# A change to a kernel

A Trainium2 kernel in raw Bass. Each change is traced through the code before it is run; then its result is given, and at the end why.

## The inputs

From the reference program:

~~~python
kernel_name = 'mk_decoder_preln_d1_seqx_r8_062bf8'
~~~

The reference program's inputs, by name, type and shape:

~~~text
x: float32 [32, 128, 128]
ctx_2048: float32 [32, 128, 256]
mask_BxS2_fk1: float32 [32, 128]
L0_attn_w_qs: float32 [128, 1024]
L0_attn_w_ks: float32 [128, 1024]
L0_attn_w_vs: float32 [128, 1024]
L0_attn_w_rel_pos_k: float32 [192, 1024]
L0_attn_rel_embed_bias: float32 [1, 8, 1, 128]
L0_attn_rel_pos_bias: float32 [1, 8, 1, 128]
L0_attn_w_out: float32 [1024, 128]
L0_attn_b_out: float32 [128]
L0_xattn_W_src: float32 [256, 256]
L0_xattn_b_src: float32 [256]
L0_xattn_W_tgt: float32 [128, 128]
L0_xattn_b_tgt: float32 [128]
L0_xattn_W_out: float32 [128, 256]
L0_xattn_b_out: float32 [128]
L0_ffn_Wqkv: float32 [6, 128, 3072]
L0_ffn_q_scale: float32 [6, 64]
L0_ffn_k_scale: float32 [6, 64]
L0_ffn_Wo: float32 [6, 1024, 128]
L0_ffn_ln_g: float32 [6, 128]
L0_ffn_ln_b: float32 [6, 128]
L0_ffn_W1: float32 [6, 128, 682]
L0_ffn_b1: float32 [6, 682]
L0_ffn_W2: float32 [6, 341, 128]
L0_ffn_b2: float32 [6, 128]
~~~

## The kernel

This version passes the check below. Parts that the changes do not touch are left out, as marked.

~~~python
import math
import numpy as np
import concourse.bass as bass
import concourse.mybir as mybir
from concourse.alu_op_type import AluOpType as ALU
from contextlib import ExitStack
F32 = mybir.dt.float32
BF16 = mybir.dt.bfloat16
F32R = mybir.dt.float32r
ACT = mybir.ActivationFunctionType
X_AXIS = mybir.AxisListType.X
B, T, D = 32, 128, 128
# ... lines 13 to 17 left out
LAYERS, HL, DL = 6, 16, 64
# ... lines 19 to 21 left out
G = 4
UNITS = B * HL // G
QUAD = 4
QUADS = B // QUAD
NQ = QUAD * T
FF_CHUNKS = [(0, 128), (128, 128), (256, FF - 256)]
OUT_CHUNKS = INNER // 128
EPS = 1e-5
# ... lines 30 to 33 left out
def positional_features():
# ... lines 35 to 43 left out
    mean = np.linspace(T / n, float(T), n, dtype=f)[None, :]
    conc = (mean / f(stddev)) ** 2
    rate = mean / f(stddev ** 2)
# ... lines 47 to 69 left out
    k = f(1.0) / scale
    return np.ascontiguousarray(np.stack([cos * q, cos * k, sin * q * sign, sin * k * sign], 1).astype(f))
def band_mask():
    i, j = np.arange(T)[:, None], np.arange(T)[None, :]
    return np.where((j <= i) & (j >= i - WINDOW), 0.0, MASKED).astype(np.float32)
def head_rows():
    return (np.arange(D)[:, None] // DX == np.arange(HX)[None, :]).astype(np.float32)
CONSTANTS = {
# ... lines 78 to 86 stand in the diff
        for k in range(period):
            emit(k, i, lambda d: True)
    for i in range(bodies - peeled_last, bodies):
        for k in range(period):
# ... lines 91 to 96 stand in the diff
          W_src, b_src, W_tgt, b_tgt, W_outx, b_outx,
          Wqkv, q_scale, k_scale, Wo, ln_g, ln_b, W1, b1, W2, b2,
          pos_feats, rotary, band, head_rows_in, eye, out):
    ctx = ExitStack()
    with ctx:
        def sb(name, shape, dt=F32):
            return ctx.enter_context(nc.sbuf_tensor(name, shape, dt))
# ... lines 104 to 107 left out
        ident = sb("ident", [128, 128])
# ... lines 109 to 111 left out
        mean_w = sb("mean_w", [128, 128])
        neg_half = sb("neg_half", [128, 2 * G])
        x_all = sb("x_all", [128, B, D])
        zT = sb("zT", [128, B, T])
# ... lines 116 to 121 left out
        own_crossed = sb("own_crossed", [128, 2, 4, 2 * G, DL])
        own = own_crossed[:, 0]
        crossed = own_crossed[:, 1]
        wqkv_raw = own_crossed[:, :, :, :, :].rearrange("p a b h n -> p (a b h n)")[:, 0:3 * INNER]
# ... lines 126 to 138 left out
        def wait_apart(eng, semaphore, value):
            eng.wait_ge(semaphore, value)
            eng.sem_inc(passed[id(eng)], 1)
# ... lines 142 to 158 left out
        mrow = sb1("mrow", [128, B, T])
        mcol = sb1("mcol", [128, B])
# ... lines 161 to 176 left out
        mask_raw = sbs("mask_raw", [B, T])
# ... lines 178 to 180 left out
        W0_LOADS = [
# ... lines 182 to 196 left out
            (ident[:, :], eye), (band_f[:, :], band),
        ]
        def setup_tensor(pe):
# ... lines 200 to 209 left out
            for h in range(H0):
                bank = banks[n[0] % 2]
                group(*[(bank[:, 128 * j:128 * j + 128], w[:, h * DK:(h + 1) * DK], ident[:, :], True, True, True)
# ... lines 213 to 226 left out
            group(*[(bank[:, (2 * c + o) * 128:(2 * c + o) * 128 + 128], src_raw[:, o, c * 128:(c + 1) * 128],
                     ident[:, :], True, True, True) for c in range(2) for o in range(2)])
            bank = banks[n[0] % 2]
            group((bank[:, 0:128], tgt_raw[:, :], ident[:, :], True, True, True),
                  (bank[:, 128:256], outx_raw[:, 0:128], ident[:, :], True, True, True),
                  (bank[:, 256:384], outx_raw[:, 128:256], ident[:, :], True, True, True),
                  (bank[:, 384:384 + B], mask_raw[:, :], ident[0:B, 0:B], True, True, True))
        def setup_vector(dve):
# ... lines 235 to 242 left out
            nc.vector.tensor_copy(ident_bf[:, :], ident[:, :]).then_inc(const_cast, 1)
            nc.vector.tensor_copy(band_bf[:, :, :], band_f[:, :].unsqueeze(1).to_broadcast([128, 2, T])).then_inc(const_cast, 1)
            for h in range(H0):
# ... lines 246 to 251 left out
                nc.vector.tensor_copy(pb_rep[:, :], pbias[:, h:h + 1].to_broadcast([128, 128])).then_inc(setup_cp, 1)
                bank = banks[n[0] % 2]
                take(lambda: nc.vector.tensor_scalar(A_w[:, h, :], bank[:, 0:128], SCORE_SCALE0, None, ALU.mult),
# ... lines 255 to 257 left out
                take(lambda: nc.vector.tensor_scalar(C_w[:, h, :], bank[:, 0:NR], SCORE_SCALE0, None, ALU.mult),
# ... lines 259 to 262 left out
            take(lambda: nc.vector.tensor_copy(tgtT[:, :], bank[:, 0:128]),
                 lambda: nc.vector.tensor_copy(outxT[:, :, :], bank[:, 128:384].rearrange("p (c n) -> p c n", c=2)),
                 lambda: nc.vector.tensor_copy(mcol[:, :], bank[:, 384:384 + B]))
# ... lines 266 to 320 left out
        def part1_sync(sp):
            def emit(k, i, on):
# ... lines 323 to 337 left out
            pipeline(sp, B, 2, 0, emit, peeled=2)
# ... lines 339 to 341 left out
        def part1_tensor(pe):
            def emit(k, i, on):
# ... lines 344 to 346 left out
                if on(0):
# ... lines 348 to 352 left out
                    nc.tensor.transpose(SMALL_T, xh[:, i0, :], ident[:, :]).then_inc(S1["xhT_mm"], 1)
                if on(1):
# ... lines 355 to 359 left out
                    for c in range(2):
                        last = nc.tensor.transpose(CTX_T[:, c * 128:c * 128 + 128], ctx_sb[:, i1, c * 128:c * 128 + 128], ident[:, :])
# ... lines 362 to 371 left out
                if on(3):
# ... lines 373 to 379 left out
                    nc.tensor.transpose(SMALL_T, zh[:, :], ident[:, :]).then_inc(S1["zT_mm"], 1)
# ... lines 381 to 400 left out
                if on(2):
                    pe.wait_ge(S1["exp2"], u2 + 1)
                    pe.wait_ge(S1["summed2"], u2 + 1)
                    for h in range(HX):
                        last = nc.tensor.transpose(W1b[h // HALF][:, h % HALF * 128:h % HALF * 128 + 128], p2[:, i2, h, :], ident[:, :])
# ... lines 406 to 411 left out
                if on(1):
# ... lines 413 to 415 left out
                    for h in range(H0):
                        last = nc.tensor.transpose(W1b[h // HALF][:, h % HALF * 128:h % HALF * 128 + 128], sc[:, i1, h, :], ident[:, :])
# ... lines 418 to 435 left out
                if on(2):
# ... lines 437 to 441 left out
                    nc.tensor.transpose(SMALL_T, upd[:, :], ident[:, :]).then_inc(S1["updT_mm"], 1)
# ... lines 443 to 449 left out
                if on(1):
# ... lines 451 to 454 left out
                    nc.tensor.transpose(SMALL_T, xh2[:, i1, :], ident[:, :]).then_inc(S1["xh2T_mm"], 1)
# ... lines 456 to 472 left out
            pipeline(pe, B, 2, 3, emit, peeled=2)
        def part1_scalar(act):
            def emit(k, i, on):
# ... lines 476 to 533 left out
            pipeline(act, B, 2, 3, emit, peeled=2)
        def part1_vector(dve):
            def batch(u):
                return bass.ds(u, 1)
            def norm_stats(src, st, mv, which, u):
                nc.vector.bn_stats(st, src).then_inc(S1["stats" + which], 1)
                wait_apart(dve, S1["stats" + which], u + 1)
                nc.vector.bn_aggr(mv, st).then_inc(S1["mean" + which], 1)
            def first_norm(u, j, again):
# ... lines 543 to 547 left out
                nc.vector.tensor_scalar(xh[:, j, :], xin, mv1[:, j, 0:1], rs1[:, j, :], ALU.subtract, ALU.mult).then_inc(S1["xh"], 1)
            def emit(k, i, on):
# ... lines 550 to 552 left out
                def pos_pair(pr):
                    dve.wait_ge(S1["pos_mm"], 4 * u0 + pr + 1)
                    nc.vector.tensor_tensor(pos_sb[:, 2 * pr:2 * pr + 2, :].rearrange("p h n -> p (h n)"), POS_PS[pr][:, 0:2 * NR],
                                            pos_c[:, 2 * pr:2 * pr + 2, :].rearrange("p h n -> p (h n)"), ALU.add).then_inc(S1["pos"], 1)
                def sum_scores(j):
                    part = sc[:, i0, HALF * j:HALF * (j + 1), :].rearrange("p h n -> p (h n)")
                    return nc.vector.tensor_tensor(part, W0[j][:, :], part, ALU.add)
                if on(2):
# ... lines 561 to 564 left out
                    for j in range(2):
                        last = nc.vector.tensor_tensor(p2[:, i2, HALF * j:HALF * (j + 1), :], W1b[j][:, :].rearrange("p (h n) -> p h n", h=HALF),
                                                       madd[:, :].unsqueeze(1).to_broadcast([128, HALF, T]), ALU.add)
# ... lines 568 to 573 left out
                    nc.vector.tensor_scalar(nmax2[:, i2, :], r2max[:, :], SCORE_SCALEX, None, ALU.mult).then_inc(S1["nmax2"], 1)
# ... lines 575 to 584 left out
                if on(0):
# ... lines 586 to 589 left out
                    for j in range(2):
                        last = nc.vector.tensor_tensor(GT[:, i0, HALF * j:HALF * (j + 1), :], W0[j][:, :].rearrange("p (h n) -> p h n", h=HALF),
                                                       u_b[:, HALF * j:HALF * (j + 1)].unsqueeze(2).to_broadcast([128, HALF, T]), ALU.add)
                    last.then_inc(S1["G"], 1)
                if on(1):
# ... lines 595 to 598 left out
                    nc.vector.scalar_tensor_tensor(kT[:, :], KQ_PS, bk[:, :], mr, ALU.add, ALU.mult).then_inc(S1["kv"], 1)
# ... lines 600 to 603 left out
                    nc.vector.tensor_tensor(vdst, V_PS.rearrange("p (h n) -> p h n", h=HX), bv_row[:, :].rearrange("p (h n) -> p h n", h=HX), ALU.add).then_inc(S1["v2b"], 1)
                    nc.vector.tensor_scalar(madd[:, :], mr, 0.0, MASKED, ALU.is_equal, ALU.mult).then_inc(S1["madd"], 1)
                    dve.wait_ge(S1["v2b"], u1 + 1)
                    nc.vector.tensor_scalar(vdst, vdst, mcol[:, batch(u1)], None, ALU.mult).then_inc(S1["v2"], 1)
                if on(-1):
                    first_norm(u0 + 1, (k + 1) % 2, reused(first, k, -1, 2))
                if on(2):
# ... lines 611 to 616 left out
                    nc.vector.tensor_tensor(upd[:, :].rearrange("p (h n) -> p h n", h=HX), o2[:, :, 0:DX],
                                            r2[:, :].unsqueeze(2).to_broadcast([128, HX, DX]), ALU.mult).then_inc(S1["upd"], 1)
                if on(1):
# ... lines 620 to 623 left out
                    nc.vector.tensor_tensor(x1[:, i1, :], O_PS, xb[:, i1, :], ALU.add).then_inc(S1["x1"], 1)
# ... lines 625 to 630 left out
                if on(1):
# ... lines 632 to 634 left out
                    nc.vector.tensor_scalar(xh2[:, i1, :], x1[:, i1, :], mv2[:, i1, 0:1], rs2[:, i1, :], ALU.subtract, ALU.mult).then_inc(S1["xh2"], 1)
                if on(0):
                    sum_scores(1).then_inc(S1["summed"], 1)
                if on(1):
# ... lines 639 to 641 left out
                    nc.vector.scalar_tensor_tensor(q2T[:, :], KQ_PS, btgt[:, :], mr, ALU.add, ALU.mult).then_inc(S1["q2T"], 1)
                if on(2):
# ... lines 644 to 646 left out
                    nc.vector.tensor_tensor(xout, O_PS, x1b[:, i2, :], ALU.add).then_inc(S1["x2"], 1)
# ... lines 648 to 652 left out
                if on(2):
# ... lines 654 to 656 left out
                    nc.vector.tensor_scalar(zh[:, :], xout, mv3[:, i2, 0:1], rs3[:, i2, :], ALU.subtract, ALU.mult).then_inc(S1["zh"], 1)
            first_norm(0, 0, False)
            pipeline(dve, B, 2, 2, emit, peeled=2, peeled_last=1)
        r2max = sb1("r2max", [128, HX])
        def part1_pool(pool):
            def rstd(mv, rs, which, u):
                wait_apart(pool, S1["mean" + which], u + 1)
                nc.gpsimd.tensor_scalar(rs, mv[:, 1:2], EPS, 0.0, ALU.add, ALU.add).then_inc(S1["shift" + which], 1)
                pool.wait_ge(S1["shift" + which], u + 1)
                nc.gpsimd.tensor_tensor(rs, rs, neg_half[:, 0:1], ALU.pow).then_inc(S1["rstd" + which], 1)
            def first_norm(u, j):
                rstd(mv1[:, j, :], rs1[:, j, :], "1", u)
            def emit(k, i, on):
# ... lines 670 to 672 left out
                if on(1):
                    pool.wait_ge(S1["rinv"], u1 + 1)
                    nc.gpsimd.tensor_tensor(sc[:, i1, :, :], sc[:, i1, :, :], rinv[:, i1, :].unsqueeze(2).to_broadcast([128, H0, T]), ALU.mult).then_inc(S1["pn"], 1)
                    nc.gpsimd.tensor_tensor(xb[:, i1, :], x_all[:, bass.ds(u1, 1), :].rearrange("p a n -> p (a n)"), bo0_row[:, :], ALU.add).then_inc(S1["xb"], 1)
# ... lines 677 to 679 left out
                    nc.gpsimd.tensor_tensor(kexp[:, :, :], kT[:, :].unsqueeze(1).to_broadcast([128, HX, T]),
                                            heads[:, :].unsqueeze(2).to_broadcast([128, HX, T]), ALU.mult).then_inc(S1["kexp"], 1)
                if on(-1):
                    first_norm(u0 + 1, (k + 1) % 2)
                if on(1):
                    rstd(mv2[:, i1, :], rs2[:, i1, :], "2", u1)
                    nc.gpsimd.tensor_tensor(x1b[:, i1, :], x1[:, i1, :], box_row[:, :], ALU.add).then_inc(S1["x1b"], 1)
                if on(2):
                    rstd(mv3[:, i2, :], rs3[:, i2, :], "3", u2)
            first_norm(0, 0)
            pipeline(pool, B, 2, 2, emit, peeled=2, peeled_last=1)
# ... lines 691 to 696 left out
        vecs = sb("vecs", [128, 3])
# ... lines 698 to 702 left out
        sq = sb("sq", [128, 2, 2 * G, DL])
# ... lines 704 to 716 left out
        xs4 = sb("xs4", [128, 2, QUAD, T])
        xc = sb("xc", [128, 2, NQ])
        xsq = sb("xsq", [128, 2, NQ])
        var_sb = sb("var_sb", [128, QUAD])
        rstd_rep = sb("rstd_rep", [128, QUAD, T])
        xn0 = sb("xn0", [128, NQ])
        xn_f = sb("xn_f", [128, NQ])
        xn_hi = sb("xn_hi", [128, 2, NQ], F32R)
        xn_lo = sb("xn_lo", [128, 2, NQ], F32R)
        xn = (xn_hi, xn_lo)
# ... lines 727 to 729 left out
        res = sb("res", [128, 2, QUAD, D])
        L = {n: sem("l_" + n) for n in (
            "w_attn w_ffn wqkv_hi wqkv_split w1_hi w1_split tab xs_hi xs proj_qk proj square ssum clamp rn own_crossed rot0 rot v T1 qkT S mx nm exp T2 pT PV ri o OT oT WO res").split()}
        Fm = {n: sem("f_" + n) for n in (
            "xs4 mean_mm xc sq var_mm var rstd rstd_rep rstd_mm xn0 xn_f xn_hi xn ga gelu u y_mm res").split()}
# ... lines 735 to 737 left out
        ATTN_LOADS, FFN_LOADS = 4, 10
# ... lines 739 to 743 left out
        def layer_loads(sp):
            def load_attention(l):
                if not isinstance(l, int):
                    wait_apart(sp, L["proj"], l * UNITS)
                    wait_apart(sp, L["rot0"], l * UNITS)
                    wait_apart(sp, L["tab"], l)
                    wait_apart(sp, L["WO"], l * B)
                lay = bass.ds(l, 1)
                sp.dma_start(wqkv_raw, Wqkv[lay].rearrange("a p n -> p (a n)")).then_inc(L["w_attn"], 16)
                sp.dma_start(wo[:, :, :], Wo[lay].rearrange("a (c p) n -> p (a c) n", p=128)).then_inc(L["w_attn"], 16)
                sp.dma_start(qk_scl[:, 0, :], q_scale[lay].rearrange("a n -> (a n)").partition_broadcast(128)).then_inc(L["w_attn"], 16)
                sp.dma_start(qk_scl[:, 1, :], k_scale[lay].rearrange("a n -> (a n)").partition_broadcast(128)).then_inc(L["w_attn"], 16)
            def load_ffn(l):
                lay = bass.ds(l, 1)
                if not isinstance(l, int):
                    wait_apart(sp, Fm["res"], l * QUADS)
                sp.dma_start(w1_raw[:, :], W1[lay].rearrange("a p n -> p (a n)")).then_inc(L["w_ffn"], 16)
                sp.dma_start(w2[:, 0:2, :], W2[lay, 0:256].rearrange("a (c p) n -> p (a c) n", p=128)).then_inc(L["w_ffn"], 16)
                sp.dma_start(w2[0:FF - 256, 2, :], W2[lay, 256:FF].rearrange("a p n -> p (a n)")).then_inc(L["w_ffn"], 16)
                for j, v in enumerate((ln_g, ln_b, b2)):
                    sp.dma_start(vecs[:, j:j + 1], v[lay].rearrange("a p -> p a")).then_inc(L["w_ffn"], 16)
                for half in range(2):
                    sp.dma_start(b1c[:, half, 0:2], b1[lay, half * FF:half * FF + 256].rearrange("a (c p) -> p (a c)", p=128)).then_inc(L["w_ffn"], 16)
                    sp.dma_start(b1c[0:FF - 256, half, 2:3], b1[lay, half * FF + 256:(half + 1) * FF].rearrange("a p -> p a")).then_inc(L["w_ffn"], 16)
            return load_attention, load_ffn
        def split_product(out_ap, lhsT, rhs):
# ... lines 770 to 776 stand in the diff
                def n(d):
                    return U + first + (k - d)
                if on(0):
                    bt = k // UB % 2
                    if k % UB == 0:
                        pe.wait_ge(L["xs"], NB + batch_of(i, k, 0) + 1)
                    if reused(first, k, 0, 2):
                        pe.wait_ge(L["own_crossed"], n(0) - 1)
# ... lines 785 to 787 left out
                if on(3):
# ... lines 789 to 791 left out
                    for c in range(4):
                        last = nc.tensor.transpose(qkT_ps[:, c * T:(c + 1) * T], rot[:, (k - 3) % 4, 2 * c:2 * c + 2, :].rearrange("p h n -> p (h n)"), ident[:, :])
                    last.then_inc(L["T1"], 1)
                if on(7):
# ... lines 796 to 798 left out
                    if on(9) and (k - 9) % UB == UB - 1:
                        pe.wait_ge(L["res"], NB + batch_of(i, k, 9) + 1)
                    for c in range(2):
                        last = nc.tensor.transpose(oT_ps[:, c * T:(c + 1) * T], o_sb[:, (k - 7) % 2, 2 * c:2 * c + 2, :].rearrange("p h n -> p (h n)"), ident[:, :])
# ... lines 803 to 820 left out
                if on(5):
# ... lines 822 to 824 left out
                    for h in range(G):
                        last = nc.tensor.transpose(pT_ps[:, h * T:(h + 1) * T], p[:, (k - 5) % 2, h, :], ident[:, :])
# ... lines 827 to 836 left out
                if on(8) and (k - 8) % UB == UB - 1:
                    pe.wait_ge(L["oT"], n(8) + 1)
                    if on(7):
                        pe.wait_ge(L["oT"], n(7) + 1)
                    for c in range(OUT_CHUNKS):
                        slot = (k - 8 - (UB - 1) + c // 2) % 8
                        last = nc.tensor.matmul(y_ps, wo[:, c, :], oT[:, slot, c % 2 * T:(c % 2 + 1) * T], start=(c == 0), stop=(c == OUT_CHUNKS - 1))
# ... lines 844 to 853 stand in the diff
                def n(d):
                    return U + first + (k - d)
                if on(3):
                    act.wait_ge(L["T1"], n(3) + 1)
                    if reused(first, k, 3, 2):
                        act.wait_ge(L["S"], n(3) - 1)
                    nc.scalar.activation(qkT[:, (k - 3) % 2, :, :].rearrange("p c n -> p (c n)"), qkT_ps[:, :], ACT.Copy).then_inc(L["qkT"], 1)
                if on(7):
                    act.wait_ge(L["OT"], n(7) + 1)
                    nc.scalar.activation(oT[:, (k - 7) % 8, :], oT_ps, ACT.Copy).then_inc(L["oT"], 1)
                if on(0):
                    act.wait_ge(L["proj_qk"], n(0) + 1)
                    if reused(first, k, 0, 2):
                        act.wait_ge(L["ssum"], n(0) - 1)
                    nc.scalar.activation(sq[:, k % 2, :, :].rearrange("p h n -> p (h n)"), banks[k % 2][:, :], ACT.Square).then_inc(L["square"], 1)
                if on(0):
                    act.wait_ge(L["proj"], n(0) + 1)
                    if reused(first, k, 0, 8):
                        act.wait_ge(L["PV"], n(0) - 7)
                    nc.scalar.activation(v_sb[:, k % 8, :, 0:DL], v_ps.rearrange("p (h n) -> p h n", h=G), ACT.Copy).then_inc(L["v"], 1)
                if on(4):
                    act.wait_ge(L["nm"], n(4) + 1)
                    if reused(first, k, 4, 2):
                        act.wait_ge(L["T2"], n(4) - 1)
                    for h in range(G):
# ... lines 879 to 889 stand in the diff
                hi, lo = (x[:, j, :] for x in xs)
                nc.vector.tensor_copy(hi[0:64, :], z[0:64, :])
                nc.vector.tensor_copy(hi[64:128, 1:T], z[64:128, 0:T - 1]).then_inc(L["xs_hi"], 1)
                dve.wait_ge(L["xs_hi"], NB + b + 1)
                nc.vector.tensor_tensor(lo[0:64, :], z[0:64, :], hi[0:64, :].bitcast(F32), ALU.subtract)
                nc.vector.tensor_tensor(lo[64:128, 1:T], z[64:128, 0:T - 1], hi[64:128, 1:T].bitcast(F32), ALU.subtract).then_inc(L["xs"], 1)
            def emit(k, i, on):
                first = 8 * i
                def n(d):
                    return U + first + (k - d)
                if on(1):
# ... lines 901 to 905 left out
                    nc.vector.tensor_tensor(own[:, j4, :, :].rearrange("p (a h) n -> p a h n", a=2), qk,
                                            rot_tab[:, 0:2, :].unsqueeze(2).to_broadcast([128, 2, G, DL]), ALU.mult)
                    nc.vector.tensor_tensor(crossed[:, j4, :, :].rearrange("p (a h) n -> p a h n", a=2), qk,
                                            rot_tab[:, 2:4, :].unsqueeze(2).to_broadcast([128, 2, G, DL]), ALU.mult).then_inc(L["own_crossed"], 1)
                    if reused(first, k, 1, 2):
                        dve.wait_ge(L["clamp"], n(1) - 1)
                    nc.vector.tensor_reduce(ss[:, j, :], sq[:, j, :, :], X_AXIS, ALU.add).then_inc(L["ssum"], 1)
                if on(4):
# ... lines 914 to 919 left out
                    nc.vector.tensor_tensor(nm[:, j, :, :], mx[:, j, :, :].rearrange("p o h -> p h o"),
                                            rn[:, (k - 4) % 8, 0:G].rearrange("p (h o) -> p h o", o=2), ALU.mult).then_inc(L["nm"], 1)
# ... lines 922 to 926 left out
                if on(6):
# ... lines 928 to 934 left out
                    nc.vector.tensor_tensor(o_sb[:, j, :, :], pv[:, :, 0:DL], ri[:, j, :].unsqueeze(2).to_broadcast([128, G, DL]), ALU.mult).then_inc(L["o"], 1)
                if on(8) and (k - 8) % UB == UB - 1:
# ... lines 937 to 939 left out
                    nc.vector.tensor_tensor(zb, y_ps, zb, ALU.add).then_inc(L["res"], 1)
                if on(-2) and (k + 2) % UB == 0:
                    if reused(first, k, -2, 2 * UB):
                        dve.wait_ge(L["proj"], n(-2) - UB)
                    shifted_batch(batch_of(i, k, -2), (k + 2) // UB % 2)
            dve.wait_ge(L["w_attn"], 16 * ATTN_LOADS * (l + 1))
            for a in range(2):
                last = nc.vector.tensor_tensor(rot_tab[:, 2 * a:2 * a + 2, :], rot_base[:, 2 * a:2 * a + 2, :], qk_scl[:, :, :], ALU.mult)
# ... lines 948 to 954 stand in the diff
                first = 8 * i
                def n(d):
                    return U + first + (k - d)
                j, j4 = k % 2, k % 4
                wait_apart(pool, L["ssum"], n(0) + 1)
                nc.gpsimd.tensor_scalar(ssc[:, j, :], ss[:, j, :], 1e-24, 0.0, ALU.max, ALU.add).then_inc(L["clamp"], 1)
                pool.wait_ge(L["clamp"], n(0) + 1)
                if reused(first, k, 0, 8):
                    pool.wait_ge(L["exp"], n(0) - 7)
                nc.gpsimd.tensor_tensor(rn[:, k % 8, :], ssc[:, j, :], neg_half[:, 0:2 * G], ALU.pow).then_inc(L["rn"], 1)
                pool.wait_ge(L["own_crossed"], n(0) + 1)
# ... lines 966 to 968 left out
                nc.gpsimd.tensor_tensor(rot[:, j4, :, 0:hl], own[:, j4, :, 0:hl], crossed[:, j4, :, hl:DL], ALU.add)
                nc.gpsimd.tensor_tensor(rot[:, j4, :, hl:DL], own[:, j4, :, hl:DL], crossed[:, j4, :, 0:hl], ALU.add).then_inc(L["rot0"], 1)
                pool.wait_ge(L["rn"], n(0) + 1)
                pool.wait_ge(L["rot0"], n(0) + 1)
                nc.gpsimd.tensor_tensor(rot[:, j4, G:2 * G, :], rot[:, j4, G:2 * G, :],
                                        rn[:, k % 8, G:2 * G].unsqueeze(2).to_broadcast([128, G, DL]), ALU.mult).then_inc(L["rot"], 1)
            pipeline(pool, UNITS, 8, 0, emit)
        mean_ps, var_ps, yf_ps = banks[0], banks[1], banks[7]
        def ffn_tensor(pe, l):
            Q = l * QUADS
            def emit(k, i, on):
                first = 2 * i
                def n(d):
                    return Q + first + (k - d)
                def gate_value(c):
                    turn = 3 * n(2) + c
                    g_ps, a_ps = gate_banks(c, k)
                    c0, m = FF_CHUNKS[c]
                    if not (isinstance(first, int) and 3 * (first + k - 2) + c < 2):
                        pe.wait_ge(Fm["u"], turn - 1)
                    xq = [x[:, k % 2, :] for x in xn]
# ... lines 990 to 1015 stand in the diff
                    pe.wait_ge(Fm["u"], 3 * n(3) + 3)
                    for c, (c0, m) in enumerate(FF_CHUNKS):
                        last = nc.tensor.matmul(yf_ps[:, :], w2[0:m, c, :], uf[0:m, (k - 3) % 2, c, :], start=(c == 0), stop=(c == 2))
# ... lines 1019 to 1027 stand in the diff
        def ffn_scalar(act, l):
            Q = l * QUADS
            def emit(k, i, on):
                first = 2 * i
# ... lines 1032 to 1041 stand in the diff
                        act.wait_ge(Fm["ga"], turn + 1)
                        g_ps, _ = gate_banks(c, k)
                        t = (3 * (k % 2) + c) % 2
# ... lines 1045 to 1052 stand in the diff
                first = 2 * i
# ... lines 1054 to 1081 stand in the diff
                    dve.wait_ge(Fm["y_mm"], n(3) + 1)
                    zb = zT[:, bass.ds((first + (k - 3)) * QUAD, QUAD), :].rearrange("p a n -> p (a n)")
# ... lines 1084 to 1089 stand in the diff
                c0, m = FF_CHUNKS[c]
                t = (3 * (k % 2) + c) % 2
                _, a_ps = gate_banks(c, k)
# ... lines 1093 to 1103 stand in the diff
            raw = wqkv_raw[:, cols]
            hi, lo = (w[:, :, :].rearrange("p a n -> p (a n)")[:, cols] for w in wqkv)
            nc.gpsimd.tensor_copy(hi, raw).then_inc(L["wqkv_hi"], 1)
            pool.wait_ge(L["wqkv_hi"], l * QUADS + e + 1)
            nc.gpsimd.tensor_tensor(lo, raw, hi.bitcast(F32), ALU.subtract).then_inc(L["wqkv_split"], 1)
        def ffn_pool(pool, l, has_next):
            Q = l * QUADS
            wait_apart(pool, L["w_ffn"], 16 * FFN_LOADS * (l + 1))
            nc.gpsimd.tensor_copy(w1_hi[:, :], w1_raw[:, :]).then_inc(L["w1_hi"], 1)
            pool.wait_ge(L["w1_hi"], l + 1)
            nc.gpsimd.tensor_tensor(w1_lo[:, :], w1_raw[:, :], w1_hi[:, :].bitcast(F32), ALU.subtract).then_inc(L["w1_split"], 1)
            if has_next:
                pool.wait_ge(L["w_attn"], 16 * ATTN_LOADS * (l + 2))
            def emit(k, i, on):
                first = 2 * i
                pool.wait_ge(Fm["var"], Q + first + k + 1)
                nc.gpsimd.tensor_tensor(var_sb[:, :], var_sb[:, :], neg_half[:, 0:QUAD], ALU.pow).then_inc(Fm["rstd"], 1)
                if has_next:
                    split_wqkv(pool, l + 1, first + k)
            pipeline(pool, QUADS, 2, 0, emit, peeled=2)
        def final_scalar(act):
            def emit(k, i, on):
                first = 2 * i
                if reused(first, k, 0, 2):
                    act.wait_ge(O["T_mm"], first + k - 1)
                nc.scalar.activation(zq[:, k % 2, :], zT[:, bass.ds((first + k) * QUAD, QUAD), :].rearrange("p a n -> p (a n)"), ACT.Copy).then_inc(O["copied"], 1)
            act.wait_ge(Fm["res"], LAYERS * QUADS)
            pipeline(act, QUADS, 2, 0, emit, peeled=2)
        def final_tensor(pe):
            def emit(k, i, on):
# ... lines 1134 to 1137 left out
                for a in range(QUAD):
                    last = nc.tensor.transpose(banks[k % 2][:, a * 128:(a + 1) * 128], zq[:, k % 2, a * 128:(a + 1) * 128], ident[:, :])
                last.then_inc(O["T_mm"], 1)
            pipeline(pe, QUADS, 2, 0, emit, peeled=2)
        def final_vector(dve):
            def emit(k, i, on):
# ... lines 1144 to 1147 left out
                nc.vector.tensor_tensor(res[:, k % 2, :, :].rearrange("p a n -> p (a n)"), banks[k % 2][:, :],
                                        x_all[:, bass.ds((first + k) * QUAD, QUAD), :].rearrange("p a n -> p (a n)"), ALU.add).then_inc(O["added"], 1)
            pipeline(dve, QUADS, 2, 0, emit, peeled=2)
        def final_sync(sp):
            def emit(k, i, on):
                first = 2 * i
                wait_apart(sp, O["added"], first + k + 1)
                sp.dma_start(out[bass.ds((first + k) * QUAD, QUAD)].rearrange("b t d -> t b d"), res[:, k % 2, :, :]).then_inc(O_stored[k % 2], 16)
            pipeline(sp, QUADS, 2, 0, emit, peeled=2)
            for stored in O_stored:
                sp.wait_ge(stored, 16 * QUADS // 2)
# ... lines 1159 to 1178 left out
            final_sync(sp)
        @block.tensor
        def _(pe):
            setup_tensor(pe)
            pe.wait_ge(setup_ev, SETUP_RESULTS)
            part1_tensor(pe)
            pe.wait_ge(S1["zT"], B)
# ... lines 1186 to 1193 stand in the diff
            nc.vector.memset(mean_w[:, :], 1.0 / D).then_inc(const_set, 1)
            setup_vector(dve)
            dve.wait_ge(setup_ev, SETUP_RESULTS)
            nc.vector.memset(v2[:, :, :, DX:DX + 1], 1.0).then_inc(ones_set, 1)
            dve.wait_ge(ones_set, 1)
            dve.wait_ge(loaded_x, 64)
            part1_vector(dve)
            dve.wait_ge(S1["zT"], B)
            nc.vector.nop().then_inc(part1_done, 1)
            dve.wait_ge(part1_done, 4)
            nc.vector.memset(v_sb[:, :, :, DL:DL + 1], 1.0).then_inc(ones_set, 1)
            nc.vector.memset(xs4[64:128, :, :, 0:1], 0.0).then_inc(zeroed, 1)
            dve.wait_ge(ones_set, 2)
            dve.wait_ge(zeroed, 1)
            for x in xs:
                nc.vector.tensor_copy(x[64:128, :, 0:1], xs4[64:128, :, 0, 0:1]).then_inc(zeroed, 1)
# ... lines 1210 to 1217 stand in the diff
            act.wait_ge(setup_ev, SETUP_RESULTS)
            part1_scalar(act)
            act.wait_ge(S1["zT"], B)
# ... lines 1221 to 1228 stand in the diff
            nc.gpsimd.memset(neg_half[:, :], -0.5).then_inc(half_set, 1)
            pool.wait_ge(half_set, 1)
            wait_apart(pool, L["w_attn"], 16 * ATTN_LOADS)
            for e in range(QUADS):
                split_wqkv(pool, 0, e)
            pool.wait_ge(setup_ev, SETUP_RESULTS)
            pool.wait_ge(loaded_x, 64)
            part1_pool(pool)
            pool.wait_ge(S1["zT"], B)
# ... lines 1238 to 1249 left out
def kernel(**inputs):
# ... lines 1251 to 1258 left out
    args.append(nc.dram_tensor("out_0", (B, T, D), F32, kind="ExternalOutput").ap())
# ... lines 1260 to 1262 left out
~~~

## The check

Each version is built for the chip and then run in the instruction-level simulator with its race detector on. The run must end, and the outputs must be finite and agree with the reference within bounds. A version can fail by a data race, a semaphore race, a deadlock, NaN or inf, wrong values, a read of memory that it has not written, or a refusal by the build. The simulator fills memory that was never written with NaN and refuses most reads of bytes that still belong to an earlier tile.

## Change 1, to the kernel above

~~~diff
--- before.py
+++ after.py
@@ -78,9 +78,9 @@
     "pos_feats": positional_features, "rotary": rotary_tables, "band": band_mask, "head_rows": head_rows,
     "eye": lambda: np.eye(128, dtype=np.float32),
 }
-def pipeline(eng, units, period, max_skew, emit, peeled=1, peeled_last=0):
+def pipeline(eng, units, period, max_skew, emit, peeled=1, peeled_last=0, done=0, beside=None):
     bodies = units // period
-    for i in range(peeled):
+    for i in range(done, peeled):
         for k in range(period):
             emit(k, i, lambda d, i=i, k=k: 0 <= i * period + k - d < units)
     with eng.Fori(peeled, bodies - peeled_last) as i:
@@ -91,6 +91,8 @@
             emit(k, i, lambda d, i=i, k=k: i * period + k - d < units)
     for k in range(max_skew):
         emit(k, bodies, lambda d, k=k: k - d < 0)
+        if beside:
+            beside(k)
 def reused(first, k, d, depth):
     return not (isinstance(first, int) and first + k - d < depth)
 def build(nc, x, ctx_in, mask, w_qs, w_ks, w_vs, w_rel, emb_bias, pos_bias, w_out0, b_out0,
@@ -770,7 +772,7 @@
             nc.tensor.matmul(out_ap, lhsT[1], rhs[0], start=True, stop=False)
             nc.tensor.matmul(out_ap, lhsT[0], rhs[1], start=False, stop=False)
             return nc.tensor.matmul(out_ap, lhsT[0], rhs[0], start=False, stop=True)
-        def attention_tensor(pe, l):
+        def attention_tensor(pe, l, beside):
             U, NB = l * UNITS, l * B
             def emit(k, i, on):
                 first = 8 * i
@@ -844,10 +846,10 @@
                     last.then_inc(L["WO"], 1)
             pe.wait_ge(L["w_attn"], 16 * ATTN_LOADS * (l + 1))
             pe.wait_ge(L["wqkv_split"], QUADS * (l + 1))
-            pipeline(pe, UNITS, 8, 8, emit, peeled=2)
+            pipeline(pe, UNITS, 8, 8, emit, peeled=2, beside=beside)
         def batch_of(i, k, d):
             return 2 * i + (k - d) // UB
-        def attention_scalar(act, l):
+        def attention_scalar(act, l, beside):
             U = l * UNITS
             def emit(k, i, on):
                 first = 8 * i
@@ -879,11 +881,11 @@
                         last = nc.scalar.activation(p[:, (k - 4) % 2, h, :], s_ps[:, h % 2, h // 2 * T:(h // 2 + 1) * T], ACT.Exp,
                                                     bias=nm[:, (k - 4) % 2, h // 2, h % 2:h % 2 + 1], scale=rn[:, (k - 4) % 8, h:h + 1])
                     last.then_inc(L["exp"], 1)
-            pipeline(act, UNITS, 8, 8, emit)
+            pipeline(act, UNITS, 8, 8, emit, beside=beside)
         def shift_copy(dst, src, width):
             nc.vector.tensor_copy(dst[0:64], src[0:64])
             return nc.vector.tensor_copy(dst[64:128, :, 1:T], src[64:128, :, 0:T - 1])
-        def attention_vector(dve, l):
+        def attention_vector(dve, l, beside):
             U, NB = l * UNITS, l * B
             def shifted_batch(b, j):
                 z = zT[:, bass.ds(b, 1), :].rearrange("p a n -> p (a n)")
@@ -948,7 +950,7 @@
             last.then_inc(L["tab"], 1)
             dve.wait_ge(L["tab"], l + 1)
             shifted_batch(0, 0)
-            pipeline(dve, UNITS, 8, 8, emit, peeled_last=1)
+            pipeline(dve, UNITS, 8, 8, emit, peeled_last=1, beside=beside)
         def attention_pool(pool, l):
             U = l * UNITS
             def emit(k, i, on):
@@ -990,26 +992,15 @@
                     split_product(g_ps[0:m, :], [w[:, FF + c0:FF + c0 + m] for w in w1], xq)
                     split_product(a_ps[0:m, :], [w[:, c0:c0 + m] for w in w1], xq).then_inc(Fm["ga"], 1)
                 if on(0):
-                    pe.wait_ge(Fm["xs4"], n(0) + 1)
-                    if reused(first, k, 0, 1):
-                        pe.wait_ge(Fm["xc"], n(0))
-                    nc.tensor.matmul(mean_ps[:, :], mean_w[:, :], xs4[:, k % 2, :, :].rearrange("p a n -> p (a n)"), start=True, stop=True).then_inc(Fm["mean_mm"], 1)
-                if on(1):
-                    pe.wait_ge(Fm["sq"], n(1) + 1)
-                    if reused(first, k, 1, 1):
-                        pe.wait_ge(Fm["xn0"], n(1))
-                    for a in range(QUAD):
-                        last = nc.tensor.matmul(var_ps[:, a:a + 1], xsq[:, (k - 1) % 2, a * T:(a + 1) * T], mean_w[:, 0:1], start=True, stop=True)
-                    last.then_inc(Fm["var_mm"], 1)
+                    mean(first, k)
+                if on(1):
+                    variance(first, k - 1)
                 if on(2):
                     pe.wait_ge(Fm["xn"], n(2) + 1)
                     gate_value(0)
                     gate_value(1)
                 if on(1):
-                    pe.wait_ge(Fm["rstd_rep"], n(1) + 1)
-                    for a in range(QUAD):
-                        last = nc.tensor.matmul(var_ps[:, a * T:(a + 1) * T], rstd_rep[:, a, :], ident[:, :], start=True, stop=True)
-                    last.then_inc(Fm["rstd_mm"], 1)
+                    spread_roots(first, k - 1)
                 if on(3):
                     if reused(first, k, 3, 1):
                         pe.wait_ge(Fm["res"], n(3))
@@ -1019,9 +1010,37 @@
                     last.then_inc(Fm["y_mm"], 1)
                 if on(2):
                     gate_value(2)
-            pe.wait_ge(L["w_ffn"], 16 * FFN_LOADS * (l + 1))
-            pe.wait_ge(L["w1_split"], l + 1)
-            pipeline(pe, QUADS, 2, 3, emit, peeled=2)
+            def mean(first, k):
+                pe.wait_ge(Fm["xs4"], Q + first + k + 1)
+                if reused(first, k, 0, 1):
+                    pe.wait_ge(Fm["xc"], Q + first + k)
+                nc.tensor.matmul(mean_ps[:, :], mean_w[:, :], xs4[:, k % 2, :, :].rearrange("p a n -> p (a n)"), start=True, stop=True).then_inc(Fm["mean_mm"], 1)
+            def variance(first, k):
+                pe.wait_ge(Fm["sq"], Q + first + k + 1)
+                if reused(first, k, 0, 1):
+                    pe.wait_ge(Fm["xn0"], Q + first + k)
+                for a in range(QUAD):
+                    last = nc.tensor.matmul(var_ps[:, a:a + 1], xsq[:, k % 2, a * T:(a + 1) * T], mean_w[:, 0:1], start=True, stop=True)
+                last.then_inc(Fm["var_mm"], 1)
+            def spread_roots(first, k):
+                pe.wait_ge(Fm["rstd_rep"], Q + first + k + 1)
+                for a in range(QUAD):
+                    last = nc.tensor.transpose(var_ps[:, a * T:(a + 1) * T], rstd_rep[:, a, :], ident[:, :])
+                last.then_inc(Fm["rstd_mm"], 1)
+            def beside(k):
+                if k == 2:
+                    pe.wait_ge(L["own_crossed"], (l + 1) * UNITS)
+                    mean(0, 0)
+                if k == 4:
+                    variance(0, 0)
+                    mean(0, 1)
+                if k == 6:
+                    spread_roots(0, 0)
+            def rest():
+                pe.wait_ge(L["w_ffn"], 16 * FFN_LOADS * (l + 1))
+                pe.wait_ge(L["w1_split"], l + 1)
+                pipeline(pe, QUADS, 2, 3, emit, peeled=2, done=1)
+            return beside, rest
         def gate_banks(c, k):
             t = (3 * (k % 2) + c) % 2
             return banks[2 + 2 * t], banks[3 + 2 * t]
@@ -1032,10 +1051,7 @@
                 def n(d):
                     return Q + first + (k - d)
                 if on(0):
-                    act.wait_ge(Fm["xc"], n(0) + 1)
-                    if reused(first, k, 0, 2):
-                        act.wait_ge(Fm["var_mm"], n(0) - 1)
-                    nc.scalar.activation(xsq[:, k % 2, :], xc[:, k % 2, :], ACT.Square).then_inc(Fm["sq"], 1)
+                    squares(first, k)
                 if on(2):
                     for c, (c0, m) in enumerate(FF_CHUNKS):
                         turn = 3 * n(2) + c
@@ -1045,8 +1061,18 @@
                         if not (isinstance(first, int) and 3 * (first + k - 2) + c < 2):
                             act.wait_ge(Fm["u"], turn - 1)
                         nc.scalar.activation(gel[0:m, t, :], g_ps[0:m, :], ACT.Gelu, bias=b1c[0:m, 1, c:c + 1], scale=1.0).then_inc(Fm["gelu"], 1)
-            act.wait_ge(L["w_ffn"], 16 * FFN_LOADS * (l + 1))
-            pipeline(act, QUADS, 2, 3, emit, peeled=2)
+            def squares(first, k):
+                act.wait_ge(Fm["xc"], Q + first + k + 1)
+                if reused(first, k, 0, 2):
+                    act.wait_ge(Fm["var_mm"], Q + first + k - 1)
+                nc.scalar.activation(xsq[:, k % 2, :], xc[:, k % 2, :], ACT.Square).then_inc(Fm["sq"], 1)
+            def beside(k):
+                if k in (3, 5):
+                    squares(0, k // 2 - 1)
+            def rest():
+                act.wait_ge(L["w_ffn"], 16 * FFN_LOADS * (l + 1))
+                pipeline(act, QUADS, 2, 3, emit, peeled=2, done=1)
+            return beside, rest
         def ffn_vector(dve, l):
             Q = l * QUADS
             def emit(k, i, on):
@@ -1054,28 +1080,17 @@
                 def n(d):
                     return Q + first + (k - d)
                 if on(0):
-                    dve.wait_ge(Fm["mean_mm"], n(0) + 1)
-                    dve.wait_ge(Fm["xs4"], n(0) + 1)
-                    nc.vector.tensor_tensor(xc[:, k % 2, :], xs4[:, k % 2, :, :].rearrange("p a n -> p (a n)"), mean_ps[:, :], ALU.subtract).then_inc(Fm["xc"], 1)
-                if on(1):
-                    dve.wait_ge(Fm["var_mm"], n(1) + 1)
-                    nc.vector.tensor_scalar(var_sb[:, :], var_ps[:, 0:QUAD], EPS, None, ALU.add).then_inc(Fm["var"], 1)
+                    centre(first, k)
+                if on(1):
+                    shift_variance(first, k - 1)
                 if on(2):
                     value_chunk(k, first, n, 0)
                 if on(1):
-                    dve.wait_ge(Fm["rstd"], n(1) + 1)
-                    nc.vector.tensor_copy(rstd_rep[:, :, :], var_sb[:, :].unsqueeze(2).to_broadcast([128, QUAD, T])).then_inc(Fm["rstd_rep"], 1)
+                    repeat_roots(first, k - 1)
                 if on(2):
                     value_chunk(k, first, n, 1)
                 if on(1):
-                    dve.wait_ge(Fm["rstd_mm"], n(1) + 1)
-                    nc.vector.tensor_tensor(xn0[:, :], xc[:, (k - 1) % 2, :], var_ps[:, :], ALU.mult).then_inc(Fm["xn0"], 1)
-                    dve.wait_ge(Fm["xn0"], n(1) + 1)
-                    nc.vector.tensor_scalar(xn_f[:, :], xn0[:, :], vecs[:, 0:1], vecs[:, 1:2], ALU.mult, ALU.add).then_inc(Fm["xn_f"], 1)
-                    dve.wait_ge(Fm["xn_f"], n(1) + 1)
-                    nc.vector.tensor_copy(xn_hi[:, (k - 1) % 2, :], xn_f[:, :]).then_inc(Fm["xn_hi"], 1)
-                    dve.wait_ge(Fm["xn_hi"], n(1) + 1)
-                    nc.vector.tensor_tensor(xn_lo[:, (k - 1) % 2, :], xn_f[:, :], xn_hi[:, (k - 1) % 2, :].bitcast(F32), ALU.subtract).then_inc(Fm["xn"], 1)
+                    norm(first, k - 1)
                 if on(-1):
                     shifted_quad(first + k + 1, (k + 1) % 2)
                 if on(3):
@@ -1084,6 +1099,26 @@
                     nc.vector.scalar_tensor_tensor(zb, yf_ps[:, :], vecs[:, 2:3], zb, ALU.add, ALU.add).then_inc(Fm["res"], 1)
                 if on(2):
                     value_chunk(k, first, n, 2)
+            def centre(first, k):
+                dve.wait_ge(Fm["mean_mm"], Q + first + k + 1)
+                dve.wait_ge(Fm["xs4"], Q + first + k + 1)
+                nc.vector.tensor_tensor(xc[:, k % 2, :], xs4[:, k % 2, :, :].rearrange("p a n -> p (a n)"), mean_ps[:, :], ALU.subtract).then_inc(Fm["xc"], 1)
+            def shift_variance(first, k):
+                dve.wait_ge(Fm["var_mm"], Q + first + k + 1)
+                nc.vector.tensor_scalar(var_sb[:, :], var_ps[:, 0:QUAD], EPS, None, ALU.add).then_inc(Fm["var"], 1)
+            def repeat_roots(first, k):
+                dve.wait_ge(Fm["rstd"], Q + first + k + 1)
+                nc.vector.tensor_copy(rstd_rep[:, :, :], var_sb[:, :].unsqueeze(2).to_broadcast([128, QUAD, T])).then_inc(Fm["rstd_rep"], 1)
+            def norm(first, k):
+                done = Q + first + k + 1
+                dve.wait_ge(Fm["rstd_mm"], done)
+                nc.vector.tensor_tensor(xn0[:, :], xc[:, k % 2, :], var_ps[:, :], ALU.mult).then_inc(Fm["xn0"], 1)
+                dve.wait_ge(Fm["xn0"], done)
+                nc.vector.tensor_scalar(xn_f[:, :], xn0[:, :], vecs[:, 0:1], vecs[:, 1:2], ALU.mult, ALU.add).then_inc(Fm["xn_f"], 1)
+                dve.wait_ge(Fm["xn_f"], done)
+                nc.vector.tensor_copy(xn_hi[:, k % 2, :], xn_f[:, :]).then_inc(Fm["xn_hi"], 1)
+                dve.wait_ge(Fm["xn_hi"], done)
+                nc.vector.tensor_tensor(xn_lo[:, k % 2, :], xn_f[:, :], xn_hi[:, k % 2, :].bitcast(F32), ALU.subtract).then_inc(Fm["xn"], 1)
             def shifted_quad(q, j):
                 shift_copy(xs4[:, j, :, :], zT[:, bass.ds(q * QUAD, QUAD), :], NQ).then_inc(Fm["xs4"], 1)
             def value_chunk(k, first, n, c):
@@ -1093,11 +1128,28 @@
                 dve.wait_ge(Fm["gelu"], 3 * n(2) + c + 1)
                 nc.vector.scalar_tensor_tensor(uf[0:m, k % 2, c, :], a_ps[0:m, :], b1c[0:m, 0, c:c + 1], gel[0:m, t, :],
                                                ALU.add, ALU.mult).then_inc(Fm["u"], 1)
-            dve.wait_ge(L["w_ffn"], 16 * FFN_LOADS * (l + 1))
-            dve.wait_ge(L["res"], (l + 1) * B)
-            shifted_quad(0, 0)
-            pipeline(dve, QUADS, 2, 3, emit, peeled=2, peeled_last=1)
-            dve.wait_ge(Fm["res"], (l + 1) * QUADS)
+            def beside(k):
+                if k in (0, 1):
+                    dve.wait_ge(L["res"], l * B + (k + 1) * QUAD)
+                    shifted_quad(k, k)
+                if k == 2:
+                    centre(0, 0)
+                if k == 4:
+                    shift_variance(0, 0)
+                    centre(0, 1)
+                if k == 5:
+                    dve.wait_ge(L["res"], l * B + 3 * QUAD)
+                    shifted_quad(2, 0)
+                if k == 6:
+                    repeat_roots(0, 0)
+                if k == 7:
+                    dve.wait_ge(L["w_ffn"], 16 * FFN_LOADS * (l + 1))
+                    norm(0, 0)
+            def rest():
+                dve.wait_ge(L["res"], (l + 1) * B)
+                pipeline(dve, QUADS, 2, 3, emit, peeled=2, peeled_last=1, done=1)
+                dve.wait_ge(Fm["res"], (l + 1) * QUADS)
+            return beside, rest
         WQ = 3 * INNER // QUADS
         def split_wqkv(pool, l, e):
             cols = bass.ds(e * WQ, WQ)
@@ -1186,8 +1238,9 @@
             nc.tensor.nop().then_inc(part1_done, 1)
             pe.wait_ge(const_cast, 2)
             with pe.Fori(0, LAYERS) as l:
-                attention_tensor(pe, l)
-                ffn_tensor(pe, l)
+                ffn_start, ffn_rest = ffn_tensor(pe, l)
+                attention_tensor(pe, l, ffn_start)
+                ffn_rest()
             final_tensor(pe)
         @block.vector
         def _(dve):
@@ -1210,8 +1263,9 @@
             dve.wait_ge(zeroed, 3)
             dve.wait_ge(rot_in, 16)
             with dve.Fori(0, LAYERS) as l:
-                attention_vector(dve, l)
-                ffn_vector(dve, l)
+                ffn_start, ffn_rest = ffn_vector(dve, l)
+                attention_vector(dve, l, ffn_start)
+                ffn_rest()
             final_vector(dve)
         @block.scalar
         def _(act):
@@ -1221,8 +1275,9 @@
             nc.scalar.nop().then_inc(part1_done, 1)
             act.wait_ge(part1_done, 4)
             with act.Fori(0, LAYERS) as l:
-                attention_scalar(act, l)
-                ffn_scalar(act, l)
+                ffn_start, ffn_rest = ffn_scalar(act, l)
+                attention_scalar(act, l, ffn_start)
+                ffn_rest()
             final_scalar(act)
         @block.gpsimd
         def _(pool):
~~~

### Trace

1. Hunks in order.
- `pipeline` gains `done` (skips peeled bodies) and `beside(k)`, called after each tail `emit`.
- The attention functions for PE, ACT and DVE pass `beside`.
- `ffn_tensor`: `mean`, `variance`, `spread_roots` are named. They use banks[0], banks[1], xs4, xsq, rstd_rep and Fm xs4/xc/sq/xn0/mean_mm/var_mm/rstd_rep/rstd_mm. The spread becomes `nc.tensor.transpose`. Calls come at tail k = 2, 4, 6.
- `ffn_scalar`: `squares` at tail k = 3, 5 (xc, xsq).
- `ffn_vector`: `centre`, `shift_variance`, `repeat_roots`, `norm`, `shifted_quad` at tail k = 0, 1, 2, 4, 5, 6, 7.
- The layer loops create `beside` and `rest`. The Pool functions and the SP loads are unchanged.

2. Is the skipped work fully replaced? B = 32, HL = 16, G = 4 give UNITS = 128 and QUADS = 8. `done=1` drops body i=0 (k = 0, 1) in the FFN pipelines of PE, ACT and DVE.
- PE drops mean(0), mean(1), variance(0), spread(0). `beside` issues exactly those.
- ACT drops squares 0 and 1. k = 3 gives 3//2-1 = 0 and k = 5 gives 1.
- DVE drops centre 0 and 1, shift 0, repeat 0, norm 0, and quads 0, 1 and 2 (quad 0 came before the pipeline). All are present.
- Each semaphore of the moved steps rises by one per quad as before, so the counts agree.

3. Is zT final for the early quads? UB is not printed, but `slot = (k - 8 - (UB - 1) + c // 2) % 8` with OUT_CHUNKS = 8 takes four units per batch, so UB = 4. The tail has i = 16, and on(8) fires the batch end at k = 3 (unit 123, batch 30) and k = 7 (unit 127, batch 31). At tail k = 0, DVE has emitted res for batches 0 to 29. The waits for l*B + 4, + 8 and + 12 refer to increments already issued on that queue. They can be met.

4. Does `mean(0, 0)` overwrite banks[0] while attention still reads it? Projections write `banks[k % 2]`; unit 126 used bank 0 and unit 127 bank 1. The PE waits `L["own_crossed"], (l + 1) * UNITS`, so the DVE reads are complete. The ACT square is the other reader. PE also waits `Fm["xs4"]` for quad 0, issued by DVE after tail emit(0), whose ssum reduces `sq[:, j]` of unit 127. The square wait for that read is in the omitted 901-905, so this close is only partial. Later, `variance` waits `Fm["sq"]`, which ACT posts after its own earlier squares in its FIFO.

5. Is bank 1 or a buffer reused too early? variance(0,0) writes var_ps after sq 0. shift_variance waits var_mm, Pool waits var, repeat_roots waits rstd, spread_roots waits rstd_rep, and norm waits rstd_mm. xs4 slot 0 is rewritten at DVE k = 5, after centre(0,0), which waited mean_mm, so PE's read is over. xc slot 1 is written at k = 4, apart from slot 0. The transpose takes fp32 128x128 input and an fp32 identity and writes fp32 into PSUM. It yields rstd_rep.T, the same result as `rstd_rep` as lhsT times ident. Legal.

6. Who supplies `Fm["rstd"]` while attention is still in its tail? Only `ffn_pool`, after `attention_pool` has run all 128 units. In the printed lines Pool attention needs ssum, own_crossed and `L["exp"]`, with max_skew 0, so it finishes early. `ffn_pool` then waits `L["w_ffn"]` at 16*10*(l+1), and with a following layer:
`if has_next: pool.wait_ge(L["w_attn"], 16 * ATTN_LOADS * (l + 2))`.
This stands before the pipeline whose emit waits var and increments rstd. For l = 0 the value is 128. Layer 0's loads give 64, so layer 1's four DMAs must complete first.

7. What do layer 1's loads wait for? `load_attention(l)` uses the index of the layer being loaded (`Wqkv[lay]`). In a loop it waits proj and rot0 at l*UNITS, tab at l, and `wait_apart(sp, L["WO"], l * B)`. For layer 1 that is WO >= 32. The SP caller is left out. The loads cannot be the unguarded int form without overwriting buffers in use: `wqkv_raw` is a view of `own_crossed`, and `wo` is a single buffer read by attention's output matmuls.

8. When does WO reach 32? `last.then_inc(L["WO"], 1)` lies in the block `on(8) and (k - 8) % UB == UB - 1`, once per batch. Tail k = 3 gives 31 and tail k = 7 gives 32. PE's program order in the tail is emit(6), beside(6), emit(7). beside(6) runs `spread_roots(0, 0)`, whose first line is `pe.wait_ge(Fm["rstd_rep"], Q + first + k + 1)`, i.e. >= 1 for l = 0.

9. Follow that wait. rstd_rep 1 comes from DVE beside(6), `repeat_roots(0, 0)`, which waits `Fm["rstd"]` >= 1. rstd 1 comes from Pool's pow, behind w_attn >= 128. w_attn 128 needs SP's layer 1 loads, behind WO >= 32. WO 32 needs PE emit(7), behind rstd_rep >= 1. The cycle closes: PE -> DVE -> Pool -> SP -> PE.

10. Can any link be met otherwise? The semaphores count upward across layers (Q = l*QUADS, U = l*UNITS), and at l = 0 Fm["rstd_rep"] and Fm["rstd"] start at zero with no other incrementer printed. The Pool queue is in order, so pow cannot pass the w_attn wait. The PE reorder window described in the Trainium skill's "TensorE: Matmul & The Clock Gate" only pulls weight loads ahead of matmuls; matmuls stay in program order, and the wait sits in the instruction stream. In the old order PE finished attention, with WO at 32, before any FFN wait on rstd_rep, so the same Pool wait was harmless. Only has_next false would avoid it, and layers 0 to 4 have a next layer whose weights `split_wqkv` must prepare.

11. Remaining places. DVE beside(7) waits w_ffn for the current layer, whose load in `load_ffn` waits at most for `Fm["res"]` of the previous layer; no cycle there. `split_wqkv` for the next layer starts after var(0), which follows `var_mm`, posted by PE behind all of its projections, so wqkv is free.

12. Weighing. Steps 2, 3 and 5 show faithful moves, and step 4 leaves only a read whose wait is not printed. Steps 6 to 9 give a wait cycle in the first layer on every schedule, arising from `spread_roots(0, 0)` placed before `WO` can be complete. The forecast is that the run stops in layer 0's attention tail, with PE at rstd_rep, DVE at rstd, Pool at w_attn and SP at WO.

Verdict before the run: it deadlocks (chance of passing: 3 in 100).

### Result

The version deadlocked.

~~~text
DeadlockException: Deadlock detected!
simulate(): machine quiescent with 42 timeline(s) still parked — deadlock:
  core 0 I-212: parked on SemWait { wait: SyncWait { sync_type: semaphore, id: 212, ant_name: Some("l_WO"), wait_mode: sem_ge_reg, wait_value: None, wait_reg: Some("SP_tmp_209") }, receive_overhead_ns: 0 }
  core 0 I-2245: parked on SemWait { wait: SyncWait { sync_type: semaphore, id: 221, ant_name: Some("f_rstd_rep"), wait_mode: sem_ge_reg, wait_value: None, wait_reg: Some("PE_tmp_2163") }, receive_overhead_ns: 29 }
  core 0 I-4160: parked on SemWait { wait: SyncWait { sync_type: semaphore, id: 220, ant_name: Some("f_rstd"), wait_mode: sem_ge_reg, wait_value: None, wait_reg: Some("DVE_tmp_4112") }, receive_overhead_ns: 7 }
[cut]
~~~

## Trying a fix

Step 9 found this cycle. The cut message parks SP I-212 on l_WO, PE I-2245 on f_rstd_rep and DVE I-4160 on f_rstd; no Pool line is shown. The repair must let the first pow precede the w_attn wait, which only split_wqkv needs.

~~~diff
--- before.py
+++ after.py
@@ -1165,6 +1165,4 @@
             pool.wait_ge(L["w1_hi"], l + 1)
             nc.gpsimd.tensor_tensor(w1_lo[:, :], w1_raw[:, :], w1_hi[:, :].bitcast(F32), ALU.subtract).then_inc(L["w1_split"], 1)
-            if has_next:
-                pool.wait_ge(L["w_attn"], 16 * ATTN_LOADS * (l + 2))
             def emit(k, i, on):
                 first = 2 * i
@@ -1172,4 +1170,6 @@
                 nc.gpsimd.tensor_tensor(var_sb[:, :], var_sb[:, :], neg_half[:, 0:QUAD], ALU.pow).then_inc(Fm["rstd"], 1)
                 if has_next:
+                    if not reused(first, k, 0, 1):
+                        pool.wait_ge(L["w_attn"], 16 * ATTN_LOADS * (l + 2))
                     split_wqkv(pool, l + 1, first + k)
             pipeline(pool, QUADS, 2, 0, emit, peeled=2)
~~~

Pool now posts rstd 1 before it waits for the next weights, so DVE and PE pass quad 0 and WO can reach its count. The wait still precedes every split of the next layer, once per layer in peeled unit 0. The move adds no increment. The risk is a fault beyond the old stopping point, or an ordering race at bank 0 or in early xs4 increments; printed waits make either unlikely. Chance of passing: 84 in 100.

The patched version passed the check.

The pass confirms that the moved wait broke the cycle, with no race reported in the early bank and buffer uses; the patched version was not run on a chip. The patch cures the fault and gives up no hunk of the change. The pow of quad 1 still stands behind the next layer's loads and the first split; the wait could move later only together with the splits.

## Why change 1 failed

The deciding rule: a wait in an engine's instruction stream holds back everything behind it, and no other printed increment can raise these counts. The Trainium skill's page on debugging hangs names an unsatisfiable set of waits as a usual cause of kernel hangs, so a chip would hang too (not run). Before the change PE finished all of attention before its first FFN wait.

The trace in hindsight. The forecast was right. Step 9 decided it by closing the circle, with steps 6 to 8 supplying its counts. Three of the waits stand in the message; Pool's wait on `w_attn` does not, but moving it alone let the patched version pass, which bears it out. Step 7 had to infer the guarded form of the loads, since the SP caller is not printed; the SP wait in the message agrees with it. Step 10's "layers 0 to 4 have a next layer" rests on the unprinted Pool caller. The wait for the read left partly open in step 4 lies in left-out lines; the patch does not touch it, and the passing run reported no race there.

To carry over. When work of a later phase is moved into the tail of an earlier one, follow each new wait through every engine that feeds it, including waits in unchanged Pool and SP code, and check that none needs an increment that the waiting engine issues only behind that wait.
